# A change to a kernel

A Trainium2 kernel in raw Bass. Each change is traced through the code before it is run; then its result is given, and at the end why.

## The inputs

The reference program's inputs, by name, type and shape:

~~~text
L0_attn_video: float32 [8, 512, 128]
L0_attn_Wq: float32 [128, 128]
L0_attn_bq: float32 [128]
L0_attn_Wk: float32 [128, 128]
L0_attn_bk: float32 [128]
L0_attn_Wv: float32 [128, 128]
L0_attn_bv: float32 [128]
L0_attn_Wo: float32 [128, 128]
L0_attn_bo: float32 [128]
L0_attn_proj: float32 [32, 8]
L0_attn_W1: float32 [512, 128]
L0_attn_b1: float32 [512]
L0_attn_W2: float32 [128, 512]
L0_attn_b2: float32 [128]
L0_attn_g2: float32 [128]
L0_attn_be2: float32 [128]
L0_attn_g3: float32 [128]
L0_attn_be3: float32 [128]
L0_ffn_gate_W: float32 [8, 128]
L0_ffn_gate_b: float32 [8]
L0_ffn_wi_W: float32 [512, 128]
L0_ffn_wi_b: float32 [512]
L0_ffn_wo_W: float32 [128, 512]
L0_ffn_wo_b: float32 [128]
L0_ffn_lora_A: float32 [8, 4, 128]
L0_ffn_lora_B: float32 [8, 512, 4]
L0_c: float32 [8, 128]
L0_wmod: float32 [128, 768]
L1_attn_wq: float32 [128, 1024]
L1_attn_wk: float32 [128, 1024]
L1_attn_wv: float32 [128, 1024]
L1_attn_wo: float32 [1024, 128]
L1_attn_W1: float32 [16, 64, 64]
L1_attn_b1: float32 [16, 1, 64]
L1_attn_theta: float32 [16, 64, 1]
L1_attn_theta_bias: float32 [16, 1, 1]
L1_attn_alpha: float32 [64]
L1_attn_gamma: float32 [16, 1, 64]
L1_attn_beta: float32 [16, 1, 64]
L1_ffn_W_r: float32 [128, 128]
L1_ffn_W_k: float32 [128, 128]
L1_ffn_W_v: float32 [128, 128]
L1_ffn_mu_r: float32 [128]
L1_ffn_mu_k: float32 [128]
L1_c: float32 [8, 128]
L1_wmod: float32 [128, 768]
~~~

## The kernel

This version passes the check below. Parts that the changes do not touch are left out, as marked.

~~~python
from contextlib import ExitStack
import numpy as np
import concourse.bass as bass
from concourse import mybir
F32 = mybir.dt.float32
BF16 = mybir.dt.bfloat16
ALU = mybir.AluOpType
ACT = mybir.ActivationFunctionType
AX = mybir.AxisListType.X
B, N, D = 8, 512, 128
PAIRS = B // 2
T = N // 128
# ... lines 13 to 19 left out
H, HD, K = 16, 64, 64
NJ = N // K
HW = H * HD
HP = H // 2
HH = H // 2
# ... lines 25 to 30 stand in the diff
    where, at = {}, 0
    for name, width in spec:
        where[name] = (at, width)
        at += width
    return where, at
PACKS = {
# ... lines 37 to 44 left out
    "rows": [("bv", D), ("bo", D), ("b2", D), ("g3", D), ("be3", D), ("wo_b", D), ("gate_b", E), ("theta_bias", H)],
# ... lines 46 to 61 left out
(MIX_STATS, MIX_NORM, MIX_SHIFT, MIX_IN, MIX_OUT, N_MIX) = range(6)
SLOTS = 2 * NJ
ORDERS = {
# ... lines 65 to 71 left out
    "ACT": ("001110110010110011100111011000010111100100010010r1k0slka0vlsqqa0v1dkklae1vwdleavk11wq00ldkfefalvdqqewawkv0olff111dokqe"
            "avdlewkaw11qvq100dklfeav00dkl0ewafwvldoqf111kaqevl1000dkfw1aevdol0qwk0amfv0kfld0eqqoav0ewm1qkfdl001wae01vdlqfwaedqwvfo"
            "011e1fwdoews0ff1mm1srok10lkmmav0lqma0k1vldk1laevqdeka11vwwd00lqqafekdwvlfqaeqkvw1of0ldf11kaelqwvdmm11ae1kvq00ldkoawvf0"
            "0lde111wkfeav0qdlq1owafevkqwldf1e000kwadv0lof0kavl0eqfd0kq0eawolvqwd100kfemml1a0wvdqf1eaovm11fwqd01fdewews0s1ffo1mmr1k"
            "k0llaova01mmqvk0qld1ekamlvdewka11vq00ldkqlfawevdqfeakwwv1fol0qd11keaqlvfmmwdok11aev1l00dqkwavef00d0l111wfekavwdqoklfqa"
# ... lines 77 to 88 stand in the diff
BANKS = ("0123456710235467315607312546073461072534610725436071254360721543607215436027154360271543675467674567565764576746754654"
         "5674565764756475647564754675475675745745456456746546576576576576475746756475645746746547674654756746547564756745674567"
         "4565746654765747564574567546546547647547456476457645764567456456475465476456464567456576457657547654764576576547654765"
         "4754764565456745657645747546745745745745764764756745674567465767654764567467456456456456764567567567457465475675475764"
         "5764574574567456465745657465746576476564764674675475475474567454657645645475647565467467465746574654764576476545765467"
# ... lines 94 to 100 left out
}
def turns(engine):
    taken = dict.fromkeys(PER_TOKEN, 0)
    for what in ORDERS[engine]:
        pair, step = divmod(taken[what], PER_TOKEN[what])
# ... lines 106 to 117 stand in the diff
        def sb(name, shape, dtype=F32):
            return ctx.enter_context(nc.sbuf_tensor(name, shape, dtype))
        def new_sem(name):
            return ctx.enter_context(nc.semaphore(name))
        ps = ctx.enter_context(nc.psum_tensor("ps", [128, 8, 512], F32))
# ... lines 123 to 127 left out
        cT = tile["cols"][:, 0:2 * B].rearrange("p (l b) -> p l b", l=2)
# ... lines 129 to 144 left out
        w_theta = sb("w_theta", [128, H])
# ... lines 146 to 149 left out
        w_first = sb("w_first", [C, 2, HH, HD])
# ... lines 151 to 154 left out
        gg3 = sb("gg3", [128, 2, 2, D])
        x = sb("x", [128, 2, T, D])
        L = []
        for u in range(2):
            tiles = sb(f"tiles{u}", [128, 6, N])
# ... lines 160 to 166 stand in the diff
                big=rows_, ek=sb(f"ek{u}", [128, T, G, 129]), kmax=sb(f"kmax{u}", [128, T, H0]),
                kmx=sb(f"kmx{u}", [128, H0]), stab=sb(f"stab{u}", [H0, 1]), sd=sb(f"sd{u}", [H0, H0]),
                ctx=sb(f"ctx{u}", [128, 2, G, 32]), y=sb(f"y{u}", [128, T, D]),
                lg=sb(f"lg{u}", [128, T, E]), lm=sb(f"lm{u}", [128, T]), eq=sb(f"eq{u}", [128, T, E]),
                um=sb(f"um{u}", [128, T, 2 * E * R]), umT=sb(f"umT{u}", [128, N]),
            ))
            L[u]["rden"] = L[u]["qmax"]
            L[u]["numT"] = tiles[:, 0, :]
        xc_pair = sb("xc", [128, 2, NJ, D])
        h3_pair = sb("h3", [128, 2, NJ, 2, K])
        w_sb_t = sb("w_sb", [128, 2, 2, HH, HD])
        w_sb = w_sb_t[0:C]
        kT1_t = sb("keys1", [128, H, 2 * K])
        kT1 = kT1_t[0:C]
        qT1_t = sb("queries1", [128, H, 2 * K])
        qT1 = qT1_t[0:C]
        k_tok = sb("k_tok", [128, HW])
# ... lines 184 to 200 stand in the diff
        h4_flat, diff_flat = (t[:, :, :, :].rearrange("p j b t -> p (j b t)") for t in (h4, diff))
        kact = hat6[:, :, :].rearrange("p j d -> p (j d)")
        r_sb = h4_flat
        compose = w_sb_t[:, :, :, :, :].rearrange("p f b h d -> p (f b h d)")
# ... lines 205 to 210 left out
        s_w0 = k_sc[0:C, :, 0:HD]
        gam_bet = zq_sqq[0:2 * 32 + 1, 0:HW]
        s_part = zq_sqq[0:2 * 32 + 1, HW:HW + HW // 2].bitcast(BF16)
        s_sum = h3_pair[0:C, 0, :, :, :].rearrange("p j b t -> p (j b t)")[:, 0:HW // 2].rearrange("p (h d) -> p h d", h=H)
        s_wmod = zq_sqq[:, 0:12 * D]
        s_mask = xc_pair[:, 0, 0:FEAT // D, :].rearrange("p j d -> p (j d)")
        s_sig = mix_r[:, 0:2 * B].rearrange("p (l b) -> p l b", l=2)
        s_gate = mix_r[:, 64:64 + 8 * B].rearrange("p (n k b) -> p n k b", n=2, k=4)
        s_mean = mix_k[0:C, 0:H]
        names = [f"{n}_{u}" for n in PER_BATCH for u in range(2)] + PER_PAIR
        names += [f"filled_{i}" for i in range(8)] + [f"drained_{i}" for i in range(8)]
        S = {n: new_sem(n) for n in names}
        x_loaded = [new_sem(f"x_loaded_{u}") for u in range(2)]
        out_stored = new_sem("out_stored")
        pool_set, dve_set, act_set, pe_set = (new_sem(n) for n in ("pool_set", "dve_set", "act_set", "pe_set"))
        set_step = new_sem("set_step")
        loads = {
# ... lines 228 to 231 left out
            "ttt": [(tile["ttt"][:, :], a["ttt"]), (s_wv, a["wv1"]), (s_gam_bet, a["gam_bet_rows"].partition_broadcast(128)),
                    (s_the, a["theta"].partition_broadcast(128)), (s_w0, a["w0"].rearrange("c (h d) -> c h d", h=H))],
# ... lines 234 to 239 left out
        LEVELS = HD.bit_length() - 1
# ... lines 241 to 251 left out
        def _(pe):
# ... lines 253 to 267 left out
            def ready(name):
                b, n = fills[name]
                pe.wait_ge(S[f"drained_{b}"], n)
            loaded(pe, "mod")
            pe.wait_ge(dve_set, 1)
            for n in range(12):
                last = mm(bank[7][:, n * B:(n + 1) * B], s_wmod[:, n * D:(n + 1) * D], s_sig[:, n // 6, :], start=True, stop=True)
# ... lines 275 to 277 left out
            def transposed_hat(name, p, u, sem):
                b = begin(f"{name}{u}_{p}")
                for t in range(T):
                    pe.wait_ge(S[f"{sem}_{u}"], T * p + t + 1)
                    last = nc.tensor.transpose(bank[b][:, t * 128:(t + 1) * 128], L[u]["hat"][:, t, :], ident[:, :])
                end(last, b)
            def layer0(p, step, u):
                l = L[u]
# ... lines 286 to 443 left out
            def predict(b, src, f):
                for h in range(HH * f, HH * (f + 1)):
                    for c in range(2):
                        last = mm(bank[b][64 * c:64 * c + 64, (h % HH) * HD:(h % HH + 1) * HD],
# ... lines 448 to 454 left out
            def start_state(f):
# ... lines 456 to 460 left out
                last.then_inc(S["w_started"], 1)
            def start(p):
                for u in range(2):
                    ready(f"h3T{u}_{p}")
                b = begin(f"rate_{p}")
                for j in range(NJ):
                    last = mm(bank[b][:, j * H:(j + 1) * H], chunk(p, j), w_theta[:, :], start=True, stop=True)
# ... lines 468 to 477 left out
            def slot(what, p, s):
                p, s, j, f, g, hs, cols = slot_of(p, s)
# ... lines 480 to 484 left out
                elif what == "a":
                    b = begin(f"z_{g}")
                    pe.wait_ge(S["w_ready"], (SLOTS + 2) * p + s + 1)
# ... lines 488 to 493 left out
                elif what == "d":
                    pe.wait_ge(S["k_scaled"], g + 1)
                    pe.wait_ge(S["grad_ready"], g + 1)
                    for h in range(HH):
                        for c in range(2):
                            last = mm(bank[2 * f + c][0:C, h * HD:(h + 1) * HD], k_sc[64 * c:64 * c + 64, HH * f + h, :],
                                      grad[64 * c:64 * c + 64, h, :], start=False, stop=(h == HH - 1), skip_group_check=True)
                    last.then_inc(S["dw_done"], 1)
# ... lines 502 to 506 left out
                elif what == "e":
                    b = begin(f"zq_{g}")
                    pe.wait_ge(S["w_ready"], (SLOTS + 2) * p + s + 3)
                    ready(f"qT_{g}")
                    predict(b, qT1, f)
                elif what == "f":
                    turned(f"zT_{g}", zq_hat[:, cols], lambda: pe.wait_ge(S["zq_ready"], g + 1))
# ... lines 514 to 523 left out
            def mixing(p, step):
# ... lines 525 to 528 left out
                elif step == MIX_NORM:
                    b = begin(f"h4_{n}")
                    pe.wait_ge(S["ln6_hat"], n + 1)
# ... lines 532 to 534 left out
                elif step == MIX_IN:
                    pe.wait_ge(S["mix_ready"], 2 * n + 2)
                    b = begin(f"key_{n}")
                    end(mm(bank[b], w_kf[:, :], mix_k[:, :], start=True, stop=True), b)
                    b = begin(f"r_{n}")
# ... lines 540 to 542 left out
                elif step == MIX_OUT:
                    b = begin(f"val_{n}")
                    pe.wait_ge(S["key_ready"], n + 1)
# ... lines 546 to 571 left out
            return bank[b]
        def drained(name):
            return S[f"drained_{fills[name][0]}"]
        def ready(eng, name):
            b, n = fills[name]
# ... lines 577 to 590 stand in the diff
            def modulated(name, dst, shift, scl_):
                src = filled(act, name)
                nc.scalar.activation(dst, src, ACT.Identity, bias=shift, scale=scl_)\
                   .then_inc(drained(name), 1)
            def layer0(p, step, u):
                l, c = L[u], 2 * p + u
# ... lines 597 to 599 left out
                elif step == QKV:
                    for name, dst, dst2, bias in (("qT", "qT", "q2", b_q0), ("kT", "kT", "k2", b_k0)):
                        src = filled(act, f"{name}{u}_{p}")
                        nc.scalar.activation(l[dst][:, :], src, ACT.Identity, bias=bias[:, :])
                        nc.scalar.activation(l[dst2][:, :], src, ACT.Square, bias=bias[:, :]).then_inc(drained(f"{name}{u}_{p}"), 1)
                    src = filled(act, f"gates{u}_{p}")
                    nc.scalar.copy(g_ab0[:, u, :, :].rearrange("p k d -> p (k d)"), src[:, 0:2 * D]).then_inc(drained(f"gates{u}_{p}"), 1)
                elif step == K_MAX:
                    for n in range(2):
                        for r in range(2):
                            src = filled(act, f"xk{u}{n}{r}_{p}").rearrange("p (t g f) -> p t g f", t=2, g=2)
                            nc.scalar.copy(l["ek"][:, 2 * n:2 * n + 2, 2 * r:2 * r + 2, 0:128], src).then_inc(drained(f"xk{u}{n}{r}_{p}"), 1)
                elif step == STABLE:
                    for t in range(T):
                        for r in range(2):
                            ready(act, f"xq{u}{t // 2}{r}_{p}")
                        nc.scalar.activation(l["big"][:, t, :], l["big"][:, t, :], ACT.Exp).then_inc(S[f"q_exp_{u}"], 1)
                elif step == Q_FEATURES:
                    ready(act, f"kb{u}_{p}")
                    for g in range(G):
                        src = filled(act, f"fq{u}{g}_{p}")
                        nc.scalar.activation(l["qf"][:, g, :], src, ACT.Identity, bias=EPS_K).then_inc(drained(f"fq{u}{g}_{p}"), 1)
                    src = filled(act, f"ctxT{u}_{p}")
                    nc.scalar.copy(l["ctx"][:, :, :, :].rearrange("p n g d -> p (n g d)"), src[:, 0:256]).then_inc(drained(f"ctxT{u}_{p}"), 1)
                elif step == K_FEATURES:
                    for t in range(T):
# ... lines 626 to 629 left out
                        nc.scalar.activation(l["ek"][:, t, :, 0:128], l["ek"][:, t, :, 0:128], ACT.Exp).then_inc(S[f"k_exp_{u}"], 1)
                elif step == ATTEND:
                    src = filled(act, f"den{u}_{p}")
                    nc.scalar.copy(l["y"][:, :, :].rearrange("p t d -> p (t d)"), src).then_inc(drained(f"den{u}_{p}"), 1)
                    filled(act, f"num{u}_{p}")
                    nc.scalar.copy(l["numT"], bank[fills[f"num{u}_{p}"][0]]).then_inc(drained(f"num{u}_{p}"), 1)
                elif step == LN2:
                    modulated(f"x1T{u}_{p}", l["kT"][:, :], be2[:, :], g2[:, :])
                elif step in (FF1, EXPERT1):
                    name, bias = ("f1", b_1) if step == FF1 else ("f2", b_i)
                    for f in range(NF):
                        src = filled(act, f"{name}{u}{f}_{p}")
                        nc.scalar.activation(l["big"][:, f, :], src, ACT.Relu, bias=bias[:, f:f + 1]).then_inc(drained(f"{name}{u}{f}_{p}"), 1)
                elif step == LN4:
                    modulated(f"h2T{u}_{p}", l["hT"][:, :], mod_all[:, 3, c:c + 1], mod_all[:, 4, c:c + 1])
                elif step == LORA:
                    src = filled(act, f"umT{u}_{p}")
                    nc.scalar.copy(l["umT"][0:2 * E * R, :], src[0:2 * E * R, :]).then_inc(drained(f"umT{u}_{p}"), 1)
                elif step == LN5:
# ... lines 649 to 651 left out
                        filled(act, f"o{NJ - 1}_{p - 2}")
                    src = filled(act, f"h3T{u}_{p}")
                    nc.scalar.activation(h3_pair[:, p % 2, :, u, :], src.rearrange("p (j t) -> p j t", j=NJ), ACT.Identity,
                                         bias=mod_all[:, 6, c:c + 1], scale=mod_all[:, 7, c:c + 1]).then_inc(drained(f"h3T{u}_{p}"), 1)
# ... lines 656 to 662 stand in the diff
                nc.scalar.copy(w_sb[:, f, :, :, :].rearrange("p b h d -> p b (h d)"), first).then_inc(S["w_ready"], 1)
            def state(f):
                nc.scalar.copy(w_sb[:, f, :, :, :].rearrange("p b h d -> p (b h d)"),
                               ps[0:C, 2 * f:2 * f + 2, :].rearrange("p a c -> p (a c)")).then_inc(S["w_ready"], 1)
            def split_heads(key, dst, f):
                src = filled(act, key).rearrange("p (g t) -> p g t", g=4)
                d = dst[0:HD, HH * f:HH * (f + 1), :].rearrange("p (g e) t -> p g e t", e=2)
# ... lines 670 to 677 stand in the diff
                nc.scalar.copy(g_att[:, p % 2, :], src[:, 0:D]).then_inc(drained(f"g_att_{p}"), 1)
                if p == 0:
                    src = filled(act, "compose")
                    nc.scalar.copy(w_qo[:, :], src[:, 0:D])
                    nc.scalar.copy(bc_out1[:, :], src[:, D:2 * D]).then_inc(drained("compose"), 1)
            def slot(what, p, s):
                p, s, j, f, g, hs, cols = slot_of(p, s)
                if what == "k":
                    src = filled(act, f"k1_{g}")
                    if g >= 2:
                        act.wait_ge(S["k_scaled"], g - 1)
                    nc.scalar.copy(k_tok[:, cols], src).then_inc(drained(f"k1_{g}"), 1)
                elif what == "l":
                    split_heads(f"kT_{g}", kT1, f)
                elif what == "a":
                    src = filled(act, f"z_{g}")
                    if g:
                        act.wait_ge(S["z_var"], g)
# ... lines 696 to 702 stand in the diff
                elif what == "q":
                    split_heads(f"qT_{g}", qT1, f)
                elif what == "e":
                    src = filled(act, f"zq_{g}")
                    if g:
                        act.wait_ge(S["zq_var"], g)
                    nc.scalar.activation(sqq, src, ACT.Square).then_inc(S["zq_squared"], 1)
# ... lines 710 to 716 stand in the diff
            def attended(p, j):
                src = filled(act, f"o{j}_{p}")
                if NJ * p + j >= 2:
                    act.wait_ge(S["x_ttt"], NJ * p + j - 1)
                nc.scalar.copy(att1[:, j % 2, :], src[:, 0:D]).then_inc(drained(f"o{j}_{p}"), 1)
            def mixing(p, step):
                half, step = divmod(step, N_MIX)
# ... lines 724 to 730 stand in the diff
                elif step == MIX_NORM:
                    src = filled(act, f"h4_{n}").rearrange("p (j b t) -> p j b t", j=4, b=2)
                    nc.scalar.activation(h4[:, :, 0, :], src[:, :, 0, :], ACT.Identity,
                                         bias=mod_all[:, 9, 2 * p:2 * p + 1], scale=mod_all[:, 10, 2 * p:2 * p + 1])
                    nc.scalar.activation(h4[:, :, 1, :], src[:, :, 1, :], ACT.Identity,
                                         bias=mod_all[:, 9, 2 * p + 1:2 * p + 2], scale=mod_all[:, 10, 2 * p + 1:2 * p + 2]).then_inc(drained(f"h4_{n}"), 1)
                elif step == MIX_IN:
                    src = filled(act, f"key_{n}")
                    nc.scalar.activation(kact, src, ACT.Relu).then_inc(drained(f"key_{n}"), 1)
# ... lines 740 to 746 stand in the diff
                elif what == "r":
                    start(p)
                elif what == "s":
                    if p == 0:
                        act.wait_ge(S["w_started"], step + 1)
                        state(step)
                    else:
                        act.wait_ge(S["dw_done"], SLOTS * p - 1 + step)
# ... lines 755 to 763 left out
        def _(dve):
            V = nc.vector
            steps = [0]
            def counted(ins, sem):
                steps[0] += 1
                ins.then_inc(sem, 1)
                return steps[0]
            set_steps = [0]
            def link0(ins):
                set_steps[0] += 1
                ins.then_inc(set_step, 1)
                dve.wait_ge(set_step, set_steps[0])
            def go_on(ins):
                return counted(ins, S["dve_step"])
            def settled(n):
                dve.wait_ge(S["dve_step"], n)
            def link(ins):
                settled(go_on(ins))
            def over(ap, n):
                return ap.unsqueeze(1).broadcast_to([128, n, D])
            def norm_stats(name, u, src):
                l = L[u]
                for t in range(T):
                    n = go_on(V.bn_stats(l["stats"][:, t, :], src[:, t, :]))
                settled(n)
                for t in range(T):
                    last = V.bn_aggr(l["mv"][:, t, :], l["stats"][:, t, :])
# ... lines 791 to 798 stand in the diff
            def add_row(name, p, u, row):
                src = filled(dve, f"{name}{u}_{p}").rearrange("p (t d) -> p t d", t=T)
# ... lines 801 to 807 stand in the diff
                norm_stats("ln1", u, x[:, u, :, :])
            link0(V.tensor_tensor(rate[:, :], token_rate, alpha, ALU.add))
            link0(V.tensor_scalar(rate[:, :], rate[:, :], 0.0, -ROOT_HD / HD, ALU.max, ALU.mult))
            V.tensor_scalar(mu_r, mu_r, -1.0, None, ALU.add)
            V.tensor_scalar(mu_k, mu_k, -1.0, None, ALU.add)
# ... lines 813 to 815 left out
            link0(V.tensor_copy(mod_all[:, :, :].rearrange("p k b -> p (k b)"), bank[7][:, 0:12 * B]))
            of3 = mod_all[:, :, :].rearrange("p (g three) b -> p g three b", three=3)
            V.tensor_scalar(of3[:, :, 1, :], of3[:, :, 1, :], 1.0, None, ALU.add)
            gv, sign, size = of3[:, :, 2, :], s_gate[:, 0, :, :], s_gate[:, 1, :, :]
            V.tensor_scalar(sign, gv, 0.0, 2.0, ALU.is_ge, ALU.mult)
            link0(V.tensor_scalar(size, gv, -1.0, None, ALU.mult))
            link0(V.tensor_tensor(size, size, gv, ALU.max))
            link0(V.tensor_scalar(size, size, 0.25, None, ALU.max))
            last = V.scalar_tensor_tensor(gv, sign, -1.0, size, ALU.add, ALU.mult)
# ... lines 825 to 831 left out
            def layer0(p, step, u):
                l = L[u]
# ... lines 834 to 841 left out
                elif step == QKV:
                    src = filled(dve, f"v{u}_{p}").rearrange("p (t d) -> p t d", t=T)
                    V.tensor_tensor(l["v"][:, :, :], src, over(bc_v0[:, :], T), ALU.add).then_inc(drained(f"v{u}_{p}"), 1)
                    ready(dve, f"gates{u}_{p}")
                    V.tensor_tensor(gg3[:, u, 0, :], g_ab0[:, u, 0, :], bc_g3[:, :], ALU.mult)
                    link(V.tensor_tensor(gg3[:, u, 1, :], g_ab0[:, u, 0, :], bc_be3[:, :], ALU.mult))
                    go_on(V.tensor_tensor(g_ab0[:, u, 0, :], g_ab0[:, u, 1, :], bc_wo[:, :], ALU.mult))
                elif step == Q_SHIFT:
                    src = filled(dve, f"dq{u}_{p}")
                    V.tensor_copy(l["qd"][:, :, :].rearrange("p t h -> p (t h)"), src[:, 0:T * H0]).then_inc(drained(f"dq{u}_{p}"), 1)
                    for n in range(2):
                        for r in range(2):
                            ts, hr = slice(2 * n, 2 * n + 2), slice(8 * r, 8 * r + 8)
                            src = filled(dve, f"xq{u}{n}{r}_{p}").rearrange("p (t h m) -> p t h m", t=2, h=H0 // 2)
                            link(V.tensor_reduce(l["qmax"][:, ts, hr], src, AX, ALU.max))
                            if n == 0 and r == 0:
                                ready(dve, f"dq{u}_{p}")
                            link(V.tensor_tensor(l["qmax"][:, ts, hr], l["qmax"][:, ts, hr], l["qd"][:, ts, hr], ALU.add))
                            V.tensor_tensor(l["big"][:, ts, 256 * r:256 * (r + 1)].rearrange("p t (h m) -> p t h m", m=M), src,
                                            l["qmax"][:, ts, hr].unsqueeze(3).broadcast_to([128, 2, H0 // 2, M]), ALU.subtract)\
                             .then_inc(drained(f"xq{u}{n}{r}_{p}"), 1)
                elif step == K_MAX:
                    for t in range(T):
                        for r in range(2):
                            ready(dve, f"xk{u}{t // 2}{r}_{p}")
                        n = go_on(V.tensor_reduce(l["kmax"][:, t, :].rearrange("p (g h) -> p g h", g=G), l["ek"][:, t, :, 0:128].rearrange("p g (h m) -> p g h m", m=M), AX, ALU.max))
                    settled(n)
                    V.tensor_reduce(l["kmx"][:, :], l["kmax"][:, :, :].rearrange("p t h -> p h t"), AX, ALU.max).then_inc(S[f"k_max_ready_{u}"], 1)
                elif step == STABLE:
                    src = filled(dve, f"kmT{u}_{p}")
                    V.tensor_reduce(l["stab"][:, :], src[0:H0, 0:128], AX, ALU.max).then_inc(drained(f"kmT{u}_{p}"), 1)
                    ready(dve, f"kmT{u}_{p}")
                    V.tensor_scalar(l["sd"][:, :], ident[0:H0, 0:H0], l["stab"][:, :], None, ALU.mult).then_inc(S[f"k_stab_ready_{u}"], 1)
                elif step == K_SHIFT:
                    shift = filled(dve, f"kb{u}_{p}")[:, 0:T * H0].rearrange("p (t g h) -> p t g h", t=T, g=G)
                    for t in range(T):
                        e = l["ek"][:, t, :, 0:128].rearrange("p g (h m) -> p g h m", m=M)
                        off = shift[:, t].unsqueeze(3).broadcast_to([128, G, H0 // G, M])
                        if t < T - 1:
                            V.tensor_tensor(e, e, off, ALU.subtract).then_inc(S[f"k_shifted_{u}"], 1)
                        else:
                            V.tensor_tensor(e, e, off, ALU.subtract).then_inc(drained(f"kb{u}_{p}"), 1)
                elif step == CONTEXT:
                    loaded(dve, "attn2")
                    src = filled(dve, f"ctx{u}_{p}")
                    V.scalar_tensor_tensor(l["y"][:, 0, :], src[:, 0:128], src[:, 128:129], ctx_mask, ALU.add, ALU.mult)
                    V.scalar_tensor_tensor(l["y"][:, 1, :], src[:, 256:384], src[:, 384:385], ctx_mask, ALU.add, ALU.mult).then_inc(drained(f"ctx{u}_{p}"), 1)
                elif step == ATTN_T:
                    src = filled(dve, f"denT{u}_{p}").rearrange("p (t h e) -> p t h e", t=T, e=DH)
                    link(V.reciprocal(l["rden"][:, :, :], src[:, :, :, 0]))
                    V.tensor_copy(l["qT"][:, :].rearrange("p (c e) -> p c e", e=DH),
                                  l["rden"][:, :, :].rearrange("p t h -> p (t h)").unsqueeze(2).broadcast_to([128, T * H0, DH])).then_inc(drained(f"denT{u}_{p}"), 1)
                elif step == ATTN_N:
                    src = filled(dve, f"rden{u}_{p}")
                    ready(dve, f"num{u}_{p}")
                    V.tensor_tensor(l["q2"][:, :], l["numT"], src, ALU.mult).then_inc(drained(f"rden{u}_{p}"), 1)
                    biased[u] = go_on(V.tensor_tensor(x[:, u, :, :], x[:, u, :, :], over(gg3[:, u, 1, :], T), ALU.add))
# ... lines 899 to 902 left out
                    norm_apply("ln2", p, u, l["y"])
                elif step == FF2:
                    add_row("y2", p, u, bc_b2)
                    norm_stats("ln3", u, l["y"])
# ... lines 907 to 915 stand in the diff
                    settled(n)
                    norm_stats("ln4", u, x[:, u, :, :])
                elif step == LN4:
                    norm_apply("ln4", p, u, x[:, u, :, :])
                elif step == GATE:
# ... lines 921 to 923 left out
                    link(V.tensor_tensor(lg, src[:, :, 0:E], bc_gate[:, :].unsqueeze(1).broadcast_to([128, T, E]), ALU.add))
                    link(V.tensor_reduce(lm[:, :], lg, AX, ALU.max))
                    link(V.tensor_tensor(eq, lg, lm[:, :].unsqueeze(2).broadcast_to([128, T, E]), ALU.is_ge))
                    link(V.tensor_tensor(eq, eq, first[:, :].unsqueeze(1).broadcast_to([128, T, E]), ALU.mult))
                    link(V.tensor_reduce(lm[:, :], eq, AX, ALU.max))
                    link(V.tensor_tensor(eq, eq, lm[:, :].unsqueeze(2).broadcast_to([128, T, E]), ALU.is_equal))
# ... lines 930 to 934 left out
                    last.then_inc(drained(f"gate{u}_{p}"), 1)
                elif step == EXPERT1:
                    dve.wait_ge(S[f"ln4_hat_{u}"], T * (p + 1))
                    biased[u] = go_on(V.tensor_tensor(x[:, u, :, :], x[:, u, :, :], over(g_ab0[:, u, 0, :], T), ALU.add))
                elif step == EXPERT2:
                    src = filled(dve, f"y3{u}_{p}").rearrange("p (t d) -> p t d", t=T)
                    V.tensor_tensor(l["y"][:, :, :], src, over(g_ab0[:, u, 1, :], T), ALU.mult).then_inc(drained(f"y3{u}_{p}"), 1)
                    ready(dve, f"y3{u}_{p}")
                    settled(biased[u])
                    V.tensor_tensor(x[:, u, :, :], x[:, u, :, :], l["y"][:, :, :], ALU.add).then_inc(S[f"x_layer0_{u}"], 1)
# ... lines 945 to 950 left out
            def per_head(ap):
                return ap.unsqueeze(2).broadcast_to([ap.shape[0], HH, HD])
            half_way = [0, 0]
            def slot(what, p, s):
                p, s, j, f, g, hs, cols = slot_of(p, s)
                if what == "a":
# ... lines 957 to 964 stand in the diff
                    dve.wait_ge(S["g_hat"], g + 1)
                    V.tensor_tensor(gbase[:, cols], gbase[:, cols], filled(dve, f"t1_{g}"), ALU.add).then_inc(drained(f"t1_{g}"), 1)
                    ready(dve, f"t1_{g}")
                    ready(dve, f"z_{g}")
                    half_way[0] = go_on(V.tensor_tensor(tmp[:, :], gbase[:, cols], zhat[:, cols], ALU.mult))
                    half_way[1] = go_on(V.tensor_reduce(c12[:, f, 0, :], heads(gbase[:, cols]), AX, ALU.add))
                elif what == "c":
                    settled(half_way[0])
                    link(V.tensor_reduce(c12[:, f, 1, :], heads(tmp[:, :]), AX, ALU.add))
                    link(V.tensor_tensor(heads(tmp[:, :]), heads(zhat[:, cols]), per_head(c12[:, f, 1, :]), ALU.mult))
                    V.tensor_tensor(gbase[:, cols], gbase[:, cols], tmp[:, :], ALU.subtract).then_inc(S["grad_base"], 1)
                    settled(half_way[1])
                    dve.wait_ge(S["grad_base"], g + 1)
                    if g:
                        dve.wait_ge(S["dw_done"], g)
                    V.scalar_tensor_tensor(grad[:, :, :], per_head(c12[:, f, 0, :]), -1.0 / HD, heads(gbase[:, cols]), ALU.mult, ALU.add).then_inc(S["grad_ready"], 1)
# ... lines 981 to 995 stand in the diff
                n = 2 * p + half
                xh = xc_pair[:, p % 2, 4 * half:4 * half + 4, :]
                if step == MIX_STATS:
                    dve.wait_ge(S["x_ttt"], NJ * p + 4 * half + 4)
                    for j in range(4):
                        k = go_on(V.bn_stats(stats6[:, j, :], xh[:, j, :]))
                    settled(k)
                    for j in range(4):
# ... lines 1004 to 1011 stand in the diff
                elif step == MIX_SHIFT:
                    ready(dve, f"h4_{n}")
                    V.tensor_tensor(diff[:, :, :, 1:K], h4[:, :, :, 1:K], h4[:, :, :, 0:K - 1], ALU.subtract)
                    V.tensor_tensor(diff[:, 1:4, :, 0], h4[:, 1:4, :, 0], h4[:, 0:3, :, K - 1], ALU.subtract)
                    if half == 0:
                        V.tensor_copy(diff[:, 0, :, 0], h4[:, 0, :, 0])
                        link(V.tensor_copy(h4_last[:, :], h4[:, 3, :, K - 1]))
                    else:
                        link(V.tensor_tensor(diff[:, 0, :, 0], h4[:, 0, :, 0], h4_last[:, :], ALU.subtract))
                    V.scalar_tensor_tensor(mix_k[:, :], diff_flat, mu_k[:, :], h4_flat, ALU.mult, ALU.add).then_inc(S["mix_ready"], 1)
# ... lines 1022 to 1028 stand in the diff
                    o3 = diff_flat.rearrange("p (j d) -> p j d", j=4)
                    link(V.tensor_tensor(o3, o3, over(g_mix[:, :], 4), ALU.mult))
                    V.tensor_tensor(xh, xh, o3, ALU.add).then_inc(S["x_final"], 1)
            for what, p, step in turns("DVE"):
                if what in "01":
                    layer0(p, step, int(what))
                elif what == "r":
# ... lines 1036 to 1042 stand in the diff
            def load(name):
                for dst, src in loads[name]:
                    sp.dma_start(dst, src).then_inc(loaded_sem[name], 16)
            def load_x(p):
                for u in range(2):
# ... lines 1048 to 1050 left out
            def move_x(p):
                if p >= 2:
                    sp.wait_ge(out_stored, 64 * (p - 1))
                for b in range(2):
                    sp.wait_ge(S[f"x_layer0_{b}"], p + 1)
                    for odd in range(2):
                        sp.dma_start(xc_pair[64 * b:64 * b + 64, p % 2, :, :].rearrange("p (t o) d -> p t o d", o=2)[:, :, odd, :],
                                     x[64 * odd:64 * odd + 64, b, :, :]).then_inc(S["x_moved"], 16)
                sp.wait_ge(S["x_moved"], 64 * (p + 1))
            def store(p, half):
                sp.wait_ge(S["x_final"], 2 * p + half + 1)
# ... lines 1062 to 1080 left out
        def _(pool):
# ... lines 1082 to 1087 left out
            for t, value in ((ones[:, :], 1.0), (L[0]["ek"][:, :, :, 128:129], EPS_K), (L[1]["ek"][:, :, :, 128:129], EPS_K)):
# ... lines 1089 to 1099 left out
            then_all(tt(w_t1[:, n], w_k1[:, n], s_wv[:, n], ALU.subtract) for n in quarters)
# ... lines 1101 to 1107 left out
            for n in range(3):
                row = slice(32 * n, 32 * n + 1)
                if n < 2:
                    then_all(P.tensor_copy(s_part[:, n4], gam_bet[:, n4]) for n4 in quarters)
                    then(P.tensor_copy(target_bias[row, :], s_part[row]))
                    then_all(tt(gam_bet[:, n4], gam_bet[:, n4], s_part[:, n4], ALU.subtract) for n4 in quarters)
# ... lines 1114 to 1116 left out
            th = s_the.rearrange("p (h d) -> p h d", h=H)
            w = HD // 2
            while w > 1:
                then(tt(th[:, :, 0:w], th[:, :, 0:w], th[:, :, w:2 * w], ALU.add))
                w //= 2
            then(tt(w_theta[:, 0:H].unsqueeze(2), th[:, :, 0:1], th[:, :, 1:2], ALU.add))
            w = HD // 2
            then(tt(s_sum, s_w0[:, :, 0:w], s_w0[:, :, w:2 * w], ALU.add))
            while w > 2:
                w //= 2
                then(tt(s_sum[:, :, 0:w], s_sum[:, :, 0:w], s_sum[:, :, w:2 * w], ALU.add))
            then(tt(s_mean[:, :].unsqueeze(2), s_sum[:, :, 0:1], s_sum[:, :, 1:2], ALU.add))
            then(P.tensor_scalar(s_mean[:, :], s_mean[:, :], 1.0 / HD, None, ALU.mult))
            heads4 = [slice(4 * n, 4 * n + 4) for n in range(4)]
            then_all(tt(w_first[:, n // 2, 4 * (n % 2):4 * (n % 2) + 4, :], s_w0[:, heads4[n], :],
                        s_mean[:, heads4[n]].unsqueeze(2).broadcast_to([C, 4, HD]), ALU.subtract) for n in range(4))
# ... lines 1133 to 1135 left out
            then_all(P.memset(t[HD:C, 4 * n:4 * n + 4, :], 1.0) for t in (kT1, qT1) for n in range(4))
# ... lines 1137 to 1139 left out
            def per_head(ap):
                return ap.unsqueeze(2).broadcast_to([128, HH, HD])
            def slot(what, p, s):
                p, s, j, f, g, hs, cols = slot_of(p, s)
                if what == "z":
                    if g >= 2:
                        pool.wait_ge(S["grad_ready"], g - 1)
                    ready(pool, f"z_{g}")
                    P.tensor_tensor(gbase[:, cols], zhat[:, cols], gamma2[:, cols], ALU.mult).then_inc(S["g_hat"], 1)
                    ready(pool, f"k1_{g}")
                    pool.wait_ge(S["scale_ready"], g + 1)
                    P.tensor_tensor(k_sc[:, hs, 0:HD], heads(k_tok[:, cols]), per_head(scl[:, hs]), ALU.mult)
                    P.tensor_copy(k_sc[:, hs, HD:C], scl[:, hs].unsqueeze(2)).then_inc(S["k_scaled"], 1)
                elif what == "y":
                    ready(pool, f"zq_{g}")
                    pool.wait_ge(S["zq_inv"], g + 1)
                    P.tensor_tensor(heads(zq_hat[:, cols]), heads(zq_hat[:, cols]), per_head(qinv[:, hs]), ALU.mult).then_inc(S["zq_ready"], 1)
            def attended(p, j):
                ready(pool, f"o{j}_{p}")
                n, at = NJ * p + j, att1[:, j % 2, :]
                P.tensor_tensor(at, at, bc_out1[:, :], ALU.add).then_inc(S["att_step"], 1)
                pool.wait_ge(S["att_step"], 2 * n + 1)
                ready(pool, f"g_att_{p}")
                P.tensor_tensor(at, at, g_att[:, p % 2, :], ALU.mult).then_inc(S["att_step"], 1)
                pool.wait_ge(S["att_step"], 2 * n + 2)
                if j == 0:
                    pool.wait_ge(S["x_moved"], 64 * (p + 1))
                to = xc_pair[:, p % 2, j, :]
                P.tensor_tensor(to, to, at, ALU.add).then_inc(S["x_ttt"], 1)
# ... lines 1169 to 1173 left out
def laid_out(i):
# ... lines 1175 to 1200 left out
    w0 = np.concatenate([v["L1_attn_W1"].transpose(1, 0, 2).reshape(HD, HW), row("L1_attn_b1")])
# ... lines 1202 to 1212 left out
~~~

## The check

Each version is built for the chip and then run in the instruction-level simulator with its race detector on. The run must end, and the outputs must be finite and agree with the reference within bounds. A version can fail by a data race, a semaphore race, a deadlock, NaN or inf, wrong values, a read of memory that it has not written, or a refusal by the build. The simulator fills memory that was never written with NaN and refuses most reads of bytes that still belong to an earlier tile.

## Change 1, to the kernel above

~~~diff
--- before.py
+++ after.py
@@ -25,6 +25,7 @@
 HALF = HH * HD
 C = HD + 1
 EPS_K, LN_EPS, TTT_EPS = 1e-4, 1e-5, 1e-6
+SIG_LEAST, LOG_LEAST = -80.0, -44.0
 NORM = DH ** -0.25
 ROOT_HD = 8.0
 def views(spec):
@@ -77,12 +78,11 @@
             "elvf1dqk1000oawewvd0lf0eavkk0ql0dwfaeqv0wqd1fokmm00le1al0v1dfwqe11aovfwmq0d1dfewews1fo01fmmkrlavkqlskaovdlqmmaklvdewaq"
             "mvekqldakwvedflkwfaevoqlqwdfkealvfdmmawkoveldwqqfakveldqwfaevkldwqoakvfedlfwqaevkldowqavekdwlkfafevqdmmlkofeawvqmdwflq"
             "aewvodfqfewdefwmmfoommmmmm"),
-    "DVE": ("111110001001001100111111000000111110011000001100r1001azbca0z0bcea1z1yazbecy0bc0a1zee1yay0bcz1bcaze11yebaycz111bc00aze1"
-            "bce000ayz10bcy1az0bec0yazembcyamz000b0caezye1101ba1cyezbceay0001yzebc011ymey11mmr10m01amzbac0z0bca1ez1bcaezy1bcyaemz0a"
-            "1ye0zbcy10bcae11zybc111eaz1bc00ayz1beca1z000ybec0yaez0bce0yazymmbmcaz000e0bc0ayez1100b1ycea1zbcya1mze0ybc0mey11ey111r0"
-            "mm01azambc0z0mbcea1z1bcayez0bc0yaez1ea1yzbcy1b0em11aczbcayez111b1c00aezy1bce0001yaz0byca0zbec0ayezmmybcmaze000byc0ae11"
-            "z01bcya1mze1bcyaez000b11cyme0eyy11rmmazbcazmbcamzebaczyebcayzebmyaczeybcazebcayzebcayzemmbcayzebcayzebcayzebcayzebcayz"
-            "emmbcayzebcyeayzbceymeymmmmmmm"),
+    "DVE": ("111110001001001100111111000000111110011000001100r1001azbca0z0bcea1z1azbec0bc0a1zee1a0bcz1bcaze11ebacz111bc00aze1bce000"
+             "az10bc1az0bec0azembcamz000b0caeze1101ba1cezbcea0001zebc011me11mmr10m01amzbac0z0bca1ez1bcaez1bcaemz0a1e0zbc10bcae11zbc1"
+             "11eaz1bc00az1beca1z000bec0aez0bce0azmmbmcaz000e0bc0aez1100b1cea1zbca1mze0bc0me11e111r0mm01azambc0z0mbcea1z1bcaez0bc0ae"
+             "z1ea1zbc1b0em11aczbcaez111b1c00aez1bce0001az0bca0zbec0aezmmbcmaze000bc0ae11z01bca1mze1bcaez000b11cme0e11rmmazbcazmbcam"
+             "zebaczebcazebmaczebcazebcazebcazemmbcazebcazebcazebcazebcazemmbcazebceazbcememmmmmmm"),
     "POOL": ("zzzyyzzyyzzoyyzozyzyzyoozyzyzyzyozoyyyoozzzyzyzyyzzyozozyzyyzoyzozyyzyzyzyyyoooozzzyzyzyyzzyzozyoyzyzoyzoyzyzyzyzyooyy"
              "ozozzzyyzyzyzyzoyzyzooyzzyyzoyzyzoyyzyyooo"),
 }
@@ -106,12 +106,13 @@
         taken[what] += 1
         yield what, pair, step
     assert all(n in (0, PAIRS * PER_TOKEN[what]) for what, n in taken.items()), taken
-PER_BATCH = [f"ln{n}_{what}" for n in range(1, 6) for what in ("var", "std", "hat")]
+PER_BATCH = [f"ln{n}_{what}" for n in range(1, 6) for what in ("var", "inv", "hat")]
 PER_BATCH += ["k_max_ready", "k_stab_ready", "k_shifted", "k_exp", "q_exp", "x_layer0"]
 PER_PAIR = [
-    "x_moved", "dve_step", "rate_sig", "w_started",
-    "w_ready", "z_squared", "z_var", "z_std", "scale_ready", "g_hat", "grad_base", "grad_ready", "k_scaled", "dw_done",
-    "zq_squared", "zq_inv", "zq_ready", "att_step", "zq_var", "zq_std", "ln6_var", "ln6_std", "ln6_hat", "mix_ready", "key_ready", "x_ttt", "x_final",
+    "x_moved", "dve_step", "rate_bounded", "rate_sig", "w_started",
+    "w_ready", "z_squared", "z_var", "z_inv", "scale_ready", "g_hat", "grad_base", "grad_ready", "k_scaled", "dw_done",
+    "zq_squared", "zq_inv", "zq_ready", "att_step", "zq_var", "ln6_var", "ln6_inv", "ln6_hat", "mix_ready", "key_ready", "x_ttt", "x_final",
+    "logged", "r_step", "r_done",
 ]
 def build(nc, a, out):
     with ExitStack() as ctx:
@@ -160,7 +161,7 @@
             rows_ = sb(f"feats{u}", [128, 4, 512])
             L.append(dict(
                 tiles=tiles, feats=rows_,
-                stats=sb(f"stats{u}", [128, T, 6]), mv=sb(f"mv{u}", [128, T, 2]), std=sb(f"std{u}", [128, T]),
+                stats=sb(f"stats{u}", [128, T, 6]), mv=sb(f"mv{u}", [128, T, 2]), log=sb(f"log{u}", [128, T]),
                 inv=sb(f"inv{u}", [128, T]), hat=tiles[:, 0, :].rearrange("p (t d) -> p t d", t=T), hT=tiles[:, 1, :],
                 qT=tiles[:, 2, :], q2=tiles[:, 3, :], kT=tiles[:, 4, :], k2=tiles[:, 5, :],
                 v=sb(f"v{u}", [128, T, D]), qmax=sb(f"qmax{u}", [128, T, H0]), qd=sb(f"qd{u}", [128, T, H0]), qf=tiles[:, 2:6, :],
@@ -184,17 +185,17 @@
         k_sc = sb("k_sc", [128, H, C])
         eta = sb("eta", [128, NJ, H])
         sq, tmp = sb("sq", [128, HALF]), sb("tmp", [128, HALF])
-        ssum, zstd, zinv, scl = (sb(n, [128, H]) for n in ("ssum", "zstd", "zinv", "scl"))
+        ssum, zlog, zinv, scl = (sb(n, [128, H]) for n in ("ssum", "zlog", "zinv", "scl"))
         zhat, gbase = (sb(n, [128, HW]) for n in ("zhat", "gbase"))
         c12 = sb("c12", [128, 2, 2, HH])
         grad = sb("grad", [128, HH, HD])
-        qsum, qstd, qinv = (sb(n, [128, H]) for n in ("qsum", "qstd", "qinv"))
+        qsum, qlog, qinv = (sb(n, [128, H]) for n in ("qsum", "qlog", "qinv"))
         att1 = sb("att1", [128, 2, D])
         zq_sqq = sb("zq_sqq", [128, HW + HALF])
         zq_hat, sqq = zq_sqq[:, 0:HW], zq_sqq[:, HW:HW + HALF]
         zT = sb("zT", [128, HP, 2 * K])
         stats6, mv6 = sb("stats6", [128, 4, 6]), sb("mv6", [128, 4, 2])
-        std6, inv6 = sb("std6", [128, 4]), sb("inv6", [128, 4])
+        log6, inv6 = sb("log6", [128, 4]), sb("inv6", [128, 4])
         hat6, h4, diff = sb("hat6", [128, 4, D]), sb("h4", [128, 4, 2, K]), sb("diff", [128, 4, 2, K])
         mix_r, mix_k = sb("mix_r", [128, 512]), sb("mix_k", [128, 512])
         h4_last = sb("h4_last", [128, 2])
@@ -577,14 +578,19 @@
             eng.wait_ge(S[f"drained_{b}"], n)
         @block.scalar
         def _(act):
+            nc.scalar.preload_act_table_set("natural_log_exp_and_others")
             loaded(act, "mod")
-            nc.scalar.activation(s_sig[:, :, :], cT, ACT.Sigmoid).then_inc(act_set, 1)
-            def root(name, src, dst, u=None, scale=1.0, eps=LN_EPS):
-                key = name if u is None else f"{name}_{u}"
-                nc.scalar.activation(dst, src, ACT.Sqrt, bias=eps, scale=scale).then_inc(S[key], 1)
+            act.wait_ge(set_step, 1)
+            nc.scalar.activation(s_sig[:, :, :], s_sig[:, :, :], ACT.Exp, scale=-1.0).then_inc(act_set, 1)
+            logs = [0]
+            def inverse_root(src, log, dst, sem, scale=1.0, eps=LN_EPS):
+                nc.scalar.activation(log, src, ACT.Ln, bias=eps, scale=scale).then_inc(S["logged"], 1)
+                logs[0] += 1
+                act.wait_ge(S["logged"], logs[0])
+                nc.scalar.activation(dst, log, ACT.Exp, scale=-0.5).then_inc(sem, 1)
             for u in range(2):
                 act.wait_ge(S[f"ln1_var_{u}"], 1)
-                root("ln1_std", L[u]["mv"][:, :, 1], L[u]["std"][:, :], u)
+                inverse_root(L[u]["mv"][:, :, 1], L[u]["log"][:, :], L[u]["inv"][:, :], S[f"ln1_inv_{u}"])
             loaded(act, "attn")
             act.wait_ge(dve_set, 2)
             act.wait_ge(pool_set, N_LAYER0_SET)
@@ -656,7 +662,7 @@
                 if step in roots and (p or step != LN1_STATS):
                     name = roots[step]
                     act.wait_ge(S[f"{name}_var_{u}"], p + 1)
-                    root(f"{name}_std", l["mv"][:, :, 1], l["std"][:, :], u)
+                    inverse_root(l["mv"][:, :, 1], l["log"][:, :], l["inv"][:, :], S[f"{name}_inv_{u}"])
             def state0(f):
                 first = w_first[:, f, :, :].rearrange("p h d -> p (h d)").unsqueeze(1).broadcast_to([C, 2, HALF])
                 nc.scalar.copy(ps[0:C, 2 * f:2 * f + 2, :], first)
@@ -670,8 +676,8 @@
                 nc.scalar.copy(d[:, :, 0, :], src[0:HD])
                 nc.scalar.copy(d[:, :, 1, :], src[HD:128]).then_inc(drained(key), 1)
             def start(p):
-                ready(act, f"rate_{p}")
-                nc.scalar.activation(eta[:, :, :], eta[:, :, :], ACT.Sigmoid).then_inc(S["rate_sig"], 1)
+                act.wait_ge(S["rate_bounded"], p + 1)
+                nc.scalar.activation(eta[:, :, :], eta[:, :, :], ACT.Exp, scale=-1.0).then_inc(S["rate_sig"], 1)
                 src = filled(act, f"g_att_{p}")
                 if p >= 2:
                     act.wait_ge(S["x_ttt"], NJ * (p - 1))
@@ -696,7 +702,9 @@
                     nc.scalar.activation(sq[:, :], src, ACT.Square).then_inc(S["z_squared"], 1)
                 elif what == "v":
                     act.wait_ge(S["z_var"], g + 1)
-                    nc.scalar.activation(zstd[:, hs], ssum[:, hs], ACT.Sqrt, bias=TTT_EPS * HD).then_inc(S["z_std"], 1)
+                    if g >= 2:
+                        act.wait_ge(S["scale_ready"], g - 1)
+                    inverse_root(ssum[:, hs], zlog[:, hs], zinv[:, hs], S["z_inv"], eps=TTT_EPS * HD)
                 elif what == "d":
                     act.wait_ge(S["dw_done"], g + 1)
                     state(f)
@@ -710,7 +718,9 @@
                     nc.scalar.copy(zq_hat[:, cols], src).then_inc(drained(f"zq_{g}"), 1)
                 elif what == "w":
                     act.wait_ge(S["zq_var"], g + 1)
-                    nc.scalar.activation(qstd[:, hs], qsum[:, hs], ACT.Sqrt, bias=TTT_EPS, scale=1.0 / HD).then_inc(S["zq_std"], 1)
+                    if g >= 2:
+                        act.wait_ge(S["zq_ready"], g - 1)
+                    inverse_root(qsum[:, hs], qlog[:, hs], qinv[:, hs], S["zq_inv"], scale=1.0 / HD, eps=TTT_EPS)
                 elif what == "f":
                     src = filled(act, f"zT_{g}")
                     nc.scalar.copy(zT[:, 4 * f:4 * f + 4, :].rearrange("p g t -> p (g t)"), src).then_inc(drained(f"zT_{g}"), 1)
@@ -724,7 +734,7 @@
                 n = 2 * p + half
                 if step == MIX_STATS:
                     act.wait_ge(S["ln6_var"], n + 1)
-                    nc.scalar.activation(std6[:, :], mv6[:, :, 1], ACT.Sqrt, bias=LN_EPS).then_inc(S["ln6_std"], 1)
+                    inverse_root(mv6[:, :, 1], log6[:, :], inv6[:, :], S["ln6_inv"])
                     if half == 0:
                         src = filled(act, f"g_mix_{p}")
                         nc.scalar.copy(g_mix[:, :], src[:, 0:D]).then_inc(drained(f"g_mix_{p}"), 1)
@@ -740,7 +750,13 @@
                     ready(act, f"key_{n}")
                     nc.scalar.activation(kact, kact, ACT.Square).then_inc(S["key_ready"], 1)
                     src = filled(act, f"r_{n}")
-                    nc.scalar.activation(r_sb, src, ACT.Sigmoid).then_inc(drained(f"r_{n}"), 1)
+                    nc.scalar.activation(r_sb, src, ACT.Relu, bias=-LOG_LEAST).then_inc(drained(f"r_{n}"), 1)
+                    ready(act, f"r_{n}")
+                    nc.scalar.activation(r_sb, r_sb, ACT.Exp, scale=-1.0, bias=-LOG_LEAST).then_inc(S["r_step"], 1)
+                    act.wait_ge(S["r_step"], 2 * n + 1)
+                    nc.scalar.activation(r_sb, r_sb, ACT.Ln, bias=1.0).then_inc(S["r_step"], 1)
+                    act.wait_ge(S["r_step"], 2 * n + 2)
+                    nc.scalar.activation(r_sb, r_sb, ACT.Exp, scale=-1.0).then_inc(S["r_done"], 1)
             for what, p, step in turns("ACT"):
                 if what in "01":
                     layer0(p, step, int(what))
@@ -791,8 +807,7 @@
                 last.then_inc(S[f"{name}_var_{u}"], 1)
             def norm_apply(name, p, u, src):
                 l = L[u]
-                dve.wait_ge(S[f"{name}_std_{u}"], p + 1)
-                link(V.reciprocal(l["inv"][:, :], l["std"][:, :]))
+                dve.wait_ge(S[f"{name}_inv_{u}"], p + 1)
                 for t in range(T):
                     V.tensor_scalar(l["hat"][:, t, :], src[:, t, :], l["mv"][:, t, 0:1], l["inv"][:, t:t + 1],
                                     ALU.subtract, ALU.mult).then_inc(S[f"{name}_hat_{u}"], 1)
@@ -801,7 +816,10 @@
                 V.tensor_tensor(L[u]["y"][:, :, :], src, over(row[:, :], T), ALU.add).then_inc(drained(f"{name}{u}_{p}"), 1)
                 ready(dve, f"{name}{u}_{p}")
             loaded(dve, "mod")
+            link0(V.tensor_scalar(s_sig[:, :, :], cT, SIG_LEAST, None, ALU.max))
             dve.wait_ge(act_set, 1)
+            link0(V.tensor_scalar(s_sig[:, :, :], s_sig[:, :, :], 1.0, None, ALU.add))
+            link0(V.reciprocal(s_sig[:, :, :], s_sig[:, :, :]))
             V.tensor_tensor(s_sig[:, :, :], cT, s_sig[:, :, :], ALU.mult).then_inc(dve_set, 1)
             for u in range(2):
                 dve.wait_ge(x_loaded[u], 16)
@@ -907,9 +925,9 @@
                 elif step == LN3:
                     dve.wait_ge(S[f"ln3_var_{u}"], p + 1)
                     for t in range(T):
-                        V.scalar_tensor_tensor(l["y"][:, t, :], l["y"][:, t, :], l["mv"][:, t, 0:1], gg3[:, u, 0, :], ALU.subtract, ALU.mult)
-                    dve.wait_ge(S[f"ln3_std_{u}"], p + 1)
-                    link(V.reciprocal(l["inv"][:, :], l["std"][:, :]))
+                        n = go_on(V.scalar_tensor_tensor(l["y"][:, t, :], l["y"][:, t, :], l["mv"][:, t, 0:1], gg3[:, u, 0, :], ALU.subtract, ALU.mult))
+                    settled(n)
+                    dve.wait_ge(S[f"ln3_inv_{u}"], p + 1)
                     settled(biased[u])
                     for t in range(T):
                         n = go_on(V.scalar_tensor_tensor(x[:, u, t, :], l["y"][:, t, :], l["inv"][:, t:t + 1], x[:, u, t, :], ALU.mult, ALU.add))
@@ -957,8 +975,7 @@
                     dve.wait_ge(S["z_squared"], g + 1)
                     V.tensor_reduce(ssum[:, hs], heads(sq[:, :]), AX, ALU.add).then_inc(S["z_var"], 1)
                 elif what == "z":
-                    dve.wait_ge(S["z_std"], g + 1)
-                    link(V.reciprocal(zinv[:, hs], zstd[:, hs]))
+                    dve.wait_ge(S["z_inv"], g + 1)
                     V.tensor_tensor(heads(zhat[:, cols]), heads(filled(dve, f"z_{g}")), per_head(zinv[:, hs]), ALU.mult).then_inc(drained(f"z_{g}"), 1)
                     V.tensor_tensor(scl[:, hs], zinv[:, hs], eta[:, j, hs], ALU.mult).then_inc(S["scale_ready"], 1)
                 elif what == "b":
@@ -981,15 +998,16 @@
                 elif what == "e":
                     dve.wait_ge(S["zq_squared"], g + 1)
                     V.tensor_reduce(qsum[:, hs], heads(sqq), AX, ALU.add).then_inc(S["zq_var"], 1)
-                elif what == "y":
-                    dve.wait_ge(S["zq_std"], g + 1)
-                    V.reciprocal(qinv[:, hs], qstd[:, hs]).then_inc(S["zq_inv"], 1)
             def start(p):
                 if p == 0:
                     dve.wait_ge(pool_set, N_POOL_SET)
                 src = filled(dve, f"rate_{p}")[:, 0:NJ * H].rearrange("p (j h) -> p j h", j=NJ)
                 V.tensor_tensor(eta[:, :, :], src, bc_tb[:, :].unsqueeze(1).broadcast_to([128, NJ, H]), ALU.add).then_inc(drained(f"rate_{p}"), 1)
+                ready(dve, f"rate_{p}")
+                V.tensor_scalar(eta[:, :, :], eta[:, :, :], SIG_LEAST, None, ALU.max).then_inc(S["rate_bounded"], 1)
                 dve.wait_ge(S["rate_sig"], p + 1)
+                link(V.tensor_scalar(eta[:, :, :], eta[:, :, :], 1.0, None, ALU.add))
+                link(V.reciprocal(eta[:, :, :], eta[:, :, :]))
                 link(V.tensor_scalar(eta[:, :, :], eta[:, :, :], rate[:, :], None, ALU.mult))
             def mixing(p, step):
                 half, step = divmod(step, N_MIX)
@@ -1004,8 +1022,7 @@
                         last = V.bn_aggr(mv6[:, j, :], stats6[:, j, :])
                     last.then_inc(S["ln6_var"], 1)
                 elif step == MIX_NORM:
-                    dve.wait_ge(S["ln6_std"], n + 1)
-                    link(V.reciprocal(inv6[:, :], std6[:, :]))
+                    dve.wait_ge(S["ln6_inv"], n + 1)
                     for j in range(4):
                         last = V.tensor_scalar(hat6[:, j, :], xh[:, j, :], mv6[:, j, 0:1], inv6[:, j:j + 1], ALU.subtract, ALU.mult)
                     last.then_inc(S["ln6_hat"], 1)
@@ -1022,7 +1039,7 @@
                     V.scalar_tensor_tensor(mix_r[:, :], diff_flat, mu_r[:, :], h4_flat, ALU.mult, ALU.add).then_inc(S["mix_ready"], 1)
                 elif step == MIX_OUT:
                     dve.wait_ge(S["mix_ready"], 2 * n + 2)
-                    ready(dve, f"r_{n}")
+                    dve.wait_ge(S["r_done"], n + 1)
                     V.tensor_tensor(diff_flat, filled(dve, f"val_{n}"), r_sb, ALU.mult).then_inc(drained(f"val_{n}"), 1)
                     ready(dve, f"val_{n}")
                     ready(dve, f"g_mix_{p}")
@@ -1036,7 +1053,7 @@
                     start(p)
                 elif what == "m":
                     mixing(p, step)
-                elif what in "azbcey":
+                elif what in "azbce":
                     slot(what, p, step)
         @block.sync
         def _(sp):
~~~

### Trace

**Step 1, the diff in order.**
- Two constants are added: SIG_LEAST = -80 and LOG_LEAST = -44.
- ORDERS["DVE"] is rewritten without `y`.
- Semaphores: `std` names become `inv`, `zq_std` goes, and `rate_bounded`, `logged`, `r_step`, `r_done` are new.
- Buffers `std`, `zstd`, `qstd`, `std6` become `log`, `zlog`, `qlog`, `log6` with equal shapes.
- ACT gets a table preload, an Exp for s_sig, and `inverse_root` (Ln, wait, Exp).
- ACT `start`, `v`, `w`, MIX_STATS and MIX_OUT are rewritten.
- DVE loses every reciprocal of a root. It gains clamp, add and reciprocal for s_sig and eta, and LN3 settles its own products.
- DVE MIX_OUT waits on `r_done`.

**Step 2, the order string.** Deleting `y` from the old opening `azbca0z0bcea1z1yazbecy0bc0a1zee1yay0bcz1` gives `azbca0z0bcea1z1azbec0bc0a1zee1a0bcz1`, which is the new opening. Later parts checked, such as `ebaycz111` to `ebacz111`, agree. The assertion in `turns` allows a count of 0, so no `y` at all is legal, and the relative order of the rest is kept.

**Step 3, set-up of s_sig.** DVE writes max(cT, -80) under `link0`, so set_step becomes 1. ACT waits `set_step` 1 and runs Exp with scale -1 in place; act_set becomes 1. DVE waits for that, adds 1, takes the reciprocal (each linked), multiplies by cT, and increments dve_set. PE waits `dve_set` 1. Could another increment meet ACT's wait early? `link0` is the printed incrementer, and it counts set_step for its own exact waits. The next DVE link0 comes only after act_set. The largest value is e^80, about 5.5e34, finite in fp32, and its reciprocal is about 1.8e-35, still normal.

**Step 4, inverse_root itself.** Ln writes log and increments `logged`; ACT waits for exactly logs[0]; then Exp reads log. With 64 `v`, 64 `w`, 8 mixing halves and some forty layer norms, the count stays under 200. ACT alone increments `logged`. The value is exp(-0.5·ln(scale·v + eps)), the reciprocal root, with the former bias and scale. For `v` this is ssum + TTT_EPS·HD as before. For `w` it is qsum/HD + TTT_EPS. Arguments are positive through eps, since the variances and sums of squares are not negative.

**Step 5, layer inv and mv.** The dropped `link(V.reciprocal(...))` also made DVE wait before it read mv. What covers mv now? DVE waits `{name}_inv`. ACT increments that only after `{name}_var_{u}`, which sits on the last bn_aggr; the Vector queue is strict FIFO, so the earlier aggregates precede it. Can ACT overwrite inv while an old hat op reads it? ACT's next write waits for the next var. That increment follows the hat reads on DVE, with `settled(n)` inside norm_stats between. LN3 needs y settled, and the new `settled(n)` after the four products supplies that. Its reads of inv end before `settled(n)` and norm_stats ln4. The `roots` dict itself is left out, but its names are unchanged in role.

**Step 6, z path.** zinv[:, hs] has two halves chosen by f. At g = 0 and 1 they are fresh. At g = 2, ACT `v` waits `scale_ready` 1. That increment is on the scl product of slot 0, after the zhat product, so both readers of zinv are done. At g = 63 it waits 62, set by slot 61, which uses the same half. No cycle arises: `v` already waits z_var g+1 from DVE a_g, and the order string puts z_{g-2} before a_g. ssum is safe too. DVE z_g waits `z_inv` g+1, whose Exp follows the finished Ln, before a_{g+2} rewrites that half.

**Step 7, q path; the removed block matters most here.** Removing DVE `y` removed `dve.wait_ge(S["zq_std"], g + 1)`, which had kept e_{g+2} from overwriting qsum while ACT read it. What holds it now? DVE e_{g+2} waits `zq_squared` g+3, set by ACT e_{g+2}. So w_g must precede e_{g+2} in ACT's list.
- Parsed start: e0, w0, e1, w1, e2, e3, w2, w3, e4, e5, w4, w5, e6, e7, w6, w7. w0 precedes e2, w2 precedes e4, w4 precedes e6.
- The later run `vdlewkamlvdewka` has the same at most two-deep pattern, and the tail `mvekqldakwvedflkwfaevoqlqwd` alternates e and w.

w_g also waits for its Ln through `logged` before ACT goes on, so the read of qsum is complete, not merely issued. That ordering holds without DVE `y`.

**Step 8, qinv and deadlock.** Pool y_g reads qinv and increments zq_ready to g+1. ACT w_g waits g-1, which is y_{g-2} of the same half: the write after read is ordered. Could w_g wait for a Pool op that needs a later ACT op? At w2 it needs y0, and Pool runs z0 z1 z2 first; ACT has issued v0 to v4 by then. ACT f0 already stands before w2, and zT for f0 needs zq_ready 1. For w3, f1 stands before it; for w4 and w5, f2 and f3; for w6, f4; for w7, f5. The wait is already implied there, so it adds no cycle.

**Step 9, start(p).** DVE writes eta and increments drained; `ready` closes read after write; the clamp increments rate_bounded to p+1. ACT's Exp waits for that, and DVE waits `rate_sig` p+1. Add, reciprocal and the rate product are linked one by one. The bank is released once per fill, as before. ACT and DVE already met at this step through the drain, so the extra hop is of the same shape.

**Step 10, the r gate.** Relu(x + 44), then Exp(-(·) + 44) gives e^-x bounded by e^44, about 1.3e19. Ln(1 + ·) follows, and Exp(-·) gives the sigmoid. The waits are drained r_n, then `r_step` 2n+1, then 2n+2: for n = 0 these are 1 and 2, for n = 7 they are 15 and 16. Only Relu increments drained, once for the fill. DVE waits `r_done` n+1 before it reads r_sb. Does another reader of h4_flat remain when Relu writes? Key and r matmuls read mix_k and mix_r, and r_n filled implies mix_ready 2n+2, after DVE's last read of h4.

**Step 11, MIX_NORM.** mv6 is covered through ln6_var, ACT and ln6_inv. inv6 is rewritten only after the next ln6_var, behind the four hat6 ops on the FIFO.

**Step 12, legality and resources.** The Trainium skill, "ScalarE: Activation LUTs", says natural_log_exp_and_others holds both exp and ln, and that relu, copy and identity are filler in every set; it also admits immediate scale and bias. Biases 44.0 and 1.0 are therefore legal operands of the same kind as LN_EPS. SBUF sizes do not change. Semaphores grow by three. The preload call's own behaviour is not printed.

**Step 13, weighing.** No fault emerged. The riskiest new access is DVE `e` overwriting qsum after its old wait was removed; it is closed by `dve.wait_ge(S["zq_squared"], g + 1)` with ACT's w-before-e order and the `logged` wait. Residual risk lies in unprinted lines and in Ln or Exp accuracy near e^44. The forecast is that the version should pass.

Verdict before the run: it passes the check (chance of passing: 85 in 100).

### Result

The version passed the check. It also gave the right result on a Trainium2 chip.

## Why change 1 passed

A near version failed with a data race:

~~~text
RaceCondition: Single-core race (core 0)
READ(y1) without proper synchronization with prior op WRITE(y1) which is DVE instruction #143, but this READ is only synchronized with DVE instructions through #142.
Prior Instruction I-11191 : DVE TensorScalarPtr wait:S[ln3_var_1]>=1 out=[dt.float32@y1_set:[[512, 128], [1, 128]]] in=[dt.float32@y1_set:[[512, 128], [1, 128]], dt.float32@mv1_set:[[8, 128], [1, 1]], dt.float32@gg3_set+256:[[512, 128], [1, 128]]] op0=AluOpType.subtract reverse0=False op1=AluOpType.mult reverse1=False apply_transpose=False is_tensor_scalar_addr=False is_scalar_tensor_tensor=True is_tensor_tensor_scan=False negate_second_output=False 
[cut]
~~~

From that version to this one (the hunks that bear on the fault; 8 others are left out):

~~~diff
--- before.py
+++ after.py
@@ -923,5 +926,6 @@
                     dve.wait_ge(S[f"ln3_var_{u}"], p + 1)
                     for t in range(T):
-                        V.scalar_tensor_tensor(l["y"][:, t, :], l["y"][:, t, :], l["mv"][:, t, 0:1], gg3[:, u, 0, :], ALU.subtract, ALU.mult)
+                        n = go_on(V.scalar_tensor_tensor(l["y"][:, t, :], l["y"][:, t, :], l["mv"][:, t, 0:1], gg3[:, u, 0, :], ALU.subtract, ALU.mult))
+                    settled(n)
                     dve.wait_ge(S[f"ln3_inv_{u}"], p + 1)
                     settled(biased[u])
~~~

The weakest place is DVE's LN3. In the earlier kernel the four products into `l["y"]` carried no increment, but `link(V.reciprocal(l["inv"][:, :], l["std"][:, :]))` followed them on DVE. Waiting for that later instruction's count covered the products too. The change moves the reciprocal to ACT and deletes that link. `dve.wait_ge(S[f"ln3_inv_{u}"], p + 1)` cannot replace it: ACT's chain starts from `ln3_var`, raised before the products. `settled(biased[u])` refers to a count taken in ATTN_N, earlier still. What keeps the order is `n = go_on(...)` on each product and `settled(n)` after the loop.

The near version has the bare products. Its message says the write of y1 is DVE instruction #143, while the read is synchronized only through #142. The writer, I-11191, waits `S[ln3_var_1]>=1` and has gg3 as an operand, so it is an LN3 product for u = 1. The reader is cut off; likely it is the following `scalar_tensor_tensor` into `x[:, u, t, :]`.

The rule, from the message, is that a read on the same engine needs a wait or an explicit drain covering the write. The VectorE skill page agrees that the DRAIN does not make such a read safe, yet it also reports that one intervening DVE op removed the stale read. Three other DVE instructions, products or updates of x, stand between each product and its own reader, so harm on a chip is unclear; the near version on a chip was not run.

The trace in hindsight. The forecast was right. Step 5 decided it, with "the new `settled(n)` after the four products supplies that", though it never said that the removed reciprocal link had done this before. Step 1 is false in "ACT `start`, `v`, `w`, MIX_STATS and MIX_OUT are rewritten": ACT's r chain stands under MIX_IN. Step 7 is false in "the later run `vdlewkamlvdewka`": the printed text is `1ekamlvdewka`. Its "same at most two-deep pattern" holds all the same: the ACT string is printed in full, between the kernel and the diff, and counted through it never has more than two `e` steps ahead of their `w`. Step 5's names rest on the unprinted `roots`. Recounted and holding: `logged` ends at 176, semaphores grow by three, `r_step` reaches 16. The pass settles the open doubts about the preload and the accuracy near e^44 for the check's inputs only.

To carry over. When a linked instruction is removed from an engine because its work moves elsewhere, list the earlier uncounted writes on that engine which its wait also covered, and check that each later read of them still has a wait reaching the write.
